# A change to a kernel

A Trainium2 kernel in raw Bass. Each change is traced through the code before it is run; then its result is given, and at the end why.

## The inputs

From the reference program:

~~~python
kernel_name = 'mk_adj_resnorm_d4_adj_r2_a13b54'
~~~

The reference program's inputs, by name, type and shape:

~~~text
x: float32 [4096, 128]
adj: float32 [4096, 4096]
L0_gnn_t: float32 [1]
L0_gnn_alpha: float32 [1]
L0_gnn_W: float32 [128, 128]
L0_gnn_b: float32 [128]
L1_gnn_W_msg: float32 [128, 128]
L1_gnn_b_msg: float32 [128]
L1_gnn_W_ih: float32 [384, 128]
L1_gnn_W_hh: float32 [384, 128]
L1_gnn_b_ih: float32 [384]
L1_gnn_b_hh: float32 [384]
L2_gnn_weight: float32 [128, 128]
L2_gnn_att_src: float32 [1, 4, 32]
L2_gnn_att_dst: float32 [1, 4, 32]
L2_gnn_bias: float32 [128]
L3_gnn_W: float32 [128, 128]
L3_gnn_B: float32 [128]
L3_gnn_mu: float32 [1]
L3_gnn_sigma: float32 [1]
~~~

## The kernel

This version passes the check below. Parts that the changes do not touch are left out, as marked.

~~~python
import concourse.bass as bass
from concourse import mybir
from contextlib import ExitStack
P = 128
N = 4096
F = 128
NT = N // P
CH = 512
NCH = N // CH
TPC = CH // P
TPB = 4
NBLK = NT // TPB
BW = TPB * CH
RING = 4
HEADS = 4
FO = F // HEADS
NTAU = 4
KEPT = NBLK // 2
EPS = 1e-5
CUTOFF = 0.5
TINY = 2.0 ** -60
W0T, WMT, WIT, WHT, W2T, W2N, W3N, WEND = 0, 128, 256, 640, 1024, 1152, 1280, 1408
C_BM, C_BI, C_BH, C_AD, C_AS, C_DG, CEND = 0, 1, 4, 7, 8, 9, 41
R_B0, R_B2, R_B3, R_AL, R_MU, R_SG, REND = 0, 128, 256, 384, 385, 386, 387
LN_EXP = "natural_log_exp_and_others"
HEAD_ORDER = (3, 2, 1, 0)
MASKED = 3
HALF = 2
ODD = NT // 2
PER_L0, PER_L1, PER_L2, PER_L3 = 23, 21, 17, 18
def half_masked(nt):
    return nt % 2 == 1
def masked_squares(nt):
    return sum(1 + half_masked(i) for i in range(nt + 1))
class Order:
    def __init__(self, eng, sem):
        self.eng, self.sem, self.base, self.k = eng, sem, 0, 0
    def step(self, ins):
        ins.then_inc(self.sem, 1)
        self.k += 1
    def settle(self):
        self.eng.wait_ge(self.sem, self.base + self.k)
    def enter(self, c, first, per):
        self.start, self.per = self.base + self.k, per
        self.base, self.k = self.start + (c - first) * per, 0
    def leave(self, iterations):
        assert self.k == self.per, (self.k, self.per)
        self.base, self.k = self.start + iterations * self.per, 0
def gnn_layers_kernel(nc, adjT, adj, x_nat, x_T, wpack, cpack, rpack, out):
    fp32 = mybir.dt.float32
    ALU = mybir.AluOpType
    ACT = mybir.ActivationFunctionType
    ctx = ExitStack()
    with ctx:
        def sb(name, shape):
            return ctx.enter_context(nc.sbuf_tensor(name, shape, fp32))
        def sem(name):
            return ctx.enter_context(nc.semaphore(name))
        xa = sb("xa", [P, N])
        xb = sb("xb", [P, N])
        xt = sb("xt", [P, N])
        gat = sb("gat", [P, N])
        ring = sb("ring", [P, RING, TPB, CH])
        work = sb("work", [P, 2 * NTAU * HEADS * CH])
        tau = work[:, 0:NTAU * HEADS * CH].rearrange("p (b h q) -> p b h q", b=NTAU, h=HEADS)
        tau2 = work[:, NTAU * HEADS * CH:].rearrange("p (b h q) -> p b h q", b=NTAU, h=HEADS)
        rowacc = work[:, 0:BW]
        inv = work[:, :].rearrange("p (s w) -> p s w", s=NBLK)
        kr = work[:, 0:KEPT * BW].rearrange("p (s w) -> p s w", s=KEPT)
        ky = work[:, KEPT * BW:].rearrange("p (s w) -> p s w", s=KEPT)
        s_dram = nc.dram_tensor("s_kept", (NCH * KEPT, P, BW), fp32).ap()
# ... lines 72 to 123 left out
        ps = ctx.enter_context(nc.psum_tensor("ps", [P, 8, CH], fp32))
        bank = [ps[:, i, :] for i in range(8)]
        def tiles(ap):
            return ap.rearrange("p (t f) -> p t f", t=TPC)
        def by_head(ap):
            return ap.rearrange("p (a f) -> p a f", f=FO)
        def chunk(c):
            return bass.ds(c * CH, CH)
        def sum_bank(c):
            return ps[:, bass.ds(c, 1), :].rearrange("p a q -> p (a q)")
        s_wp, s_cp, s_rp, s_xt, s_xt_rest = (sem("in_" + n) for n in ("weights", "columns", "rows", "xT", "xT_rest"))
        x_parts = (0, N // 8, N // 4, N // 2, N)
        s_xa = [sem(f"in_x_{i}") for i in range(RING)]
        blk_in = [sem(f"block_in_{s}") for s in range(RING)]
        s_ident, s_ones, s_bc_ps, s_bc, s_att, s_wd_ps, s_wd, s_consts, s_dt, s_dy0, s_dy1, s_dsig, s_sdg = (
            sem(n) for n in ("ident", "ones", "rows_spread", "rows_kept", "att_masked", "wd_product", "wd_kept",
                             "consts", "diag_cut", "diag_seed", "diag_inverse", "diag_s", "diag_kept"))
        dve_order, act_order = sem("dve_order"), sem("act_order")
        l0_mult, l0_sum, l0_fold, l0_acc_taken, l0_mixed, l0_deg, l0_proj, l0_var, l0_seed, l0_norm, l0_tr, \
            l0_xt_kept, l0_x_kept = (sem("l0_" + n) for n in (
                "block_multiplied", "block_summed", "rows_folded", "acc_taken", "mixed", "degree", "projected",
                "variance", "rstd_seed", "normed", "transposed", "xT_kept", "x_kept"))
        kp_cut, kp_seed, kp_inv, kp_s = (sem("kept_" + n) for n in ("cut", "seed", "inverse", "s"))
        kp_out = [sem(f"kept_stored_{j}") for j in range(KEPT)]
        kp_in = [sem(f"kept_loaded_{j}") for j in range(KEPT)]
        l1_mult, l1_acc_taken, l1_msg_ps, l1_msg, l1_rz, l1_n_ps, l1_gates, l1_npre, l1_n, l1_pre, l1_pre_tr, l1_var, \
            l1_seed, l1_norm, l1_tr, l1_xt, l1_xt_kept, l1_x_kept, l1_g_ps, l1_exps, l1_g = (
                sem("l1_" + n) for n in (
                    "block_multiplied", "acc_taken", "message_product", "message", "rz_products", "n_products", "gates",
                    "n_argument", "n", "residual", "residual_transposed", "variance", "rstd_seed", "normed",
                    "transposed", "xT_staged", "xT_kept", "x_kept", "g_products", "exps", "g_kept"))
        l2_d, l2_vnext, l2_v, l2_tau, l2_sq_g, l2_low, l2_mult, l2_acc_taken, l2_tail_tr, l2_var, l2_seed, l2_rstd, \
            l2_norm, l2_tr, l2_xt, l2_x_kept, l2_h_ps, l2_h = (sem("l2_" + n) for n in (
                "d_spread", "v_next", "v_live", "tau", "squared_pool", "low_complete", "tile_multiplied",
                "acc_taken", "tail_transposed", "variance", "rstd_seed", "rstd", "normed", "transposed",
                "xT_staged", "x_kept", "h_product", "h_kept"))
        l2_den_taken, l2_low_taken, l2_consts, l2_a_sq, l2_c_sq, l2_den_tr, l2_rden = (
            sem("l2_" + n) for n in ("denominators_taken", "low_taken", "constants", "a_squared", "c_squared",
                                     "denominators_transposed", "denominators_inverted"))
        s_sel = sem("selections")
        l3_diag, l3_rest_in = sem("l3_diagonal_part"), sem("l3_rest")
        l3_cut, l3_seed, l3_inv, l3_s, l3_mult, l3_acc_taken, l3_tr, l3_var, l3_rseed, l3_norm, l3_stored = (
            sem("l3_" + n) for n in ("cut", "seed", "inverse", "s", "block_multiplied", "acc_taken", "transposed",
                                     "variance", "rstd_seed", "normed", "stored"))
        def block_loaded(eng, layer, c, b):
            eng.wait_ge(blk_in[b % RING], 16 * (NBLK // RING * (layer * NCH + c) + b // RING + 1))
        block = ctx.enter_context(nc.Block())
        @block.sync
        def _(sp):
            def load(src, c, b):
                sp.dma_start(ring[:, b % RING, :, :].rearrange("p t q -> p (t q)"),
                             src[bass.ds(c * NBLK + b, 1)].rearrange("a p w -> (a p) w")).then_inc(blk_in[b % RING], 16)
            for b in range(RING):
                q = slice(x_parts[b], x_parts[b + 1])
                sp.dma_start(xa[:, q], x_nat[:, q]).then_inc(s_xa[b], 16)
                load(adjT, 0, b)
            sp.dma_start(rp[:, :], rpack).then_inc(s_rp, 16)
            sp.dma_start(cp[:, :], cpack).then_inc(s_cp, 16)
            sp.dma_start(wp[:, :], wpack).then_inc(s_wp, 16)
            def layer0(c, b):
                sp.wait_ge(l0_mult, c * NBLK + (b - RING + 1))
                sp.wait_ge(l0_sum, c * NBLK + (b - RING + 1))
                load(adjT, c, b)
            for b in range(RING, NBLK):
                layer0(0, b)
                if b == RING + 1:
                    sp.dma_start(xt[:, 0:2 * CH], x_T[:, 0:2 * CH]).then_inc(s_xt, 16)
            with sp.Fori(1, NCH) as c:
                for b in range(NBLK):
                    layer0(c, b)
            for b in range(RING):
                sp.wait_ge(l0_mult, NCH * NBLK - RING + b + 1)
                sp.wait_ge(l0_sum, NCH * NBLK - RING + b + 1)
                load(adjT, 0, b)
            def layer1(c, b):
                if b % 2:
                    sp.wait_ge(kp_cut, c * NBLK + (b - RING + 1))
                sp.wait_ge(l1_mult, c * NBLK + (b - RING + 1))
                load(adjT, c, b)
# ... lines 203 to 212 left out
            def layer2(c, b):
                sp.wait_ge(l2_mult, c * NT + (b - RING + 1) * TPB)
                load(adj, c, b)
            for b in range(RING, NBLK):
# ... lines 217 to 220 left out
            def load_r(c, j):
                sp.dma_start(ring[:, j, :, :].rearrange("p t q -> p (t q)"),
                             adjT[bass.ds(c * NBLK + 2 * j, 1)].rearrange("a p w -> (a p) w")).then_inc(blk_in[j], 16)
            def load_s(c, b):
                sp.dma_start(inv[:, b, :], s_dram[bass.ds(c * KEPT + b // 2, 1)].rearrange("a p w -> (a p) w"))\
                    .then_inc(kp_in[b // 2], 16)
            for j in range(RING):
                sp.wait_ge(l2_mult, NCH * NT - (RING - 1 - j) * TPB)
                load_r(0, j)
            for j in range(KEPT):
                sp.wait_ge(kp_out[j], 16 * NCH)
            sp.wait_ge(l2_mult, NCH * NT)
            for b in range(1, NBLK, 2):
                load_s(0, b)
            def layer3(c):
                for b in range(NBLK):
                    if b % 2 == 0:
                        sp.wait_ge(l3_inv, c * KEPT + (b // 2 + 1))
                        load_r(c + 1, b // 2)
                    else:
                        sp.wait_ge(l3_mult, c * NBLK + (b + 1))
                        load_s(c + 1, b)
            def store(c):
                sp.wait_ge(l3_norm, c + 1)
                sp.dma_start(out[:, chunk(c)], stage[:, :]).then_inc(l3_stored, 16)
# ... lines 246 to 253 left out
        def _(pool):
# ... lines 255 to 269 left out
            def square(c, first=False):
                for nt in range(NT):
                    k = 2 if half_masked(nt) else 3
                    pool.wait_ge(l2_tau, (c * NT + (nt + 1)) * HEADS)
                    if not (first and nt < NTAU):
                        pool.wait_ge(l2_mult, c * NT + (nt - NTAU + 1))
                    a = ring[:, nt // TPB % RING, nt % TPB, :]
                    nc.gpsimd.tensor_tensor(tau2[:, nt % NTAU, 0:k, :], tau[:, nt % NTAU, 0:k, :],
                                            a.unsqueeze(1).broadcast_to([P, k, CH]), ALU.mult).then_inc(l2_sq_g, 1)
            for j in range(KEPT):
                pool.wait_ge(kp_out[j], 16 * NCH)
# ... lines 281 to 283 left out
            def l3_rest(c, first=False):
                if not first:
                    pool.wait_ge(l3_var, c)
                at = sdg[:, bass.ds(c * TPC, TPC)].unsqueeze(2).broadcast_to([P, TPC, F])
                nc.gpsimd.tensor_tensor(tiles(t0[:, :]), tiles(xt[:, chunk(c)]), at, ALU.mult).then_inc(l3_diag, 1)
                pool.wait_ge(l3_diag, c + 1)
                nc.gpsimd.tensor_tensor(t1[:, :], t0[:, :], xb[:, chunk(c)], ALU.add).then_inc(l3_rest_in, 1)
# ... lines 291 to 297 left out
        def _(pe):
            mm = nc.tensor.matmul
            def transpose(dst, src_, done):
                for t in range(TPC):
                    last = nc.tensor.transpose(dst[:, t * P:(t + 1) * P], src_[:, t * P:(t + 1) * P], ident[:, :])
                last.then_inc(done, 1)
            def setup():
                pe.wait_ge(s_rp, 16)
                pe.wait_ge(s_ones, 1)
                mm(bank[1][:, 0:REND], ones[0:1, :], rp[0:1, :], start=True, stop=True).then_inc(s_bc_ps, 1)
                pe.wait_ge(s_wp, 16)
                pe.wait_ge(s_att, 1)
                mm(bank[2], wp[:, W2N:W2N + F], attd[:, :, :].rearrange("p h m -> p (h m)"), start=True, stop=True)
                mm(bank[3][:, 0:2 * HEADS], wp[:, W2N:W2N + F], atts[:, :], start=True, stop=True).then_inc(s_wd_ps, 1)
                pe.wait_ge(s_ident, 2)
            def products(layer, x, c, b, done):
                for t in range(TPB):
                    jt = b * TPB + t
                    last = mm(bank[0], x[:, jt * P:(jt + 1) * P], ring[:, b % RING, t, :],
                              start=(jt == 0), stop=(jt == NT - 1))
                last.then_inc(done, 1)
            def l0_degree(c):
                pe.wait_ge(l0_fold, c + 1)
                for t in range(TPC):
                    last = mm(bank[2][:, t:t + 1], rows[:, t * P:(t + 1) * P], ones[:, 0:1], start=True, stop=True)
                last.then_inc(l0_deg, 1)
            def l0_project(c):
                pe.wait_ge(l0_mixed, c + 1)
                for t in range(TPC):
                    last = mm(bank[1][:, t * P:(t + 1) * P], agg2[:, t * P:(t + 1) * P], wp[:, W0T:W0T + F],
                              start=True, stop=True)
                last.then_inc(l0_proj, 1)
            def l0_transpose(c, first):
                if not first:
                    pe.wait_ge(l0_xt_kept, c)
                pe.wait_ge(l0_norm, c + 1)
                transpose(bank[3], stage, l0_tr)
            def l0_chunk(c, tail, first_tail=False):
                for b in range(NBLK):
# ... lines 337 to 339 left out
                    if tail and b == 0:
                        pe.wait_ge(l0_acc_taken, c)
                    if not tail and b < RING:
                        pe.wait_ge(s_xa[b], 16)
                    products(0, xa, c, b, l0_mult)
                    if not tail and b == RING + 1:
                        setup()
                    if tail and b == 0:
# ... lines 348 to 356 left out
            def l2_spread(c, h, to):
                mm(to, wd[:, h, :], xt[:, chunk(c)], start=True, stop=True).then_inc(l2_d, 1)
            def l1_message(c, first):
                if not first:
                    pe.wait_ge(l1_g, c)
                pe.wait_ge(l1_acc_taken, c + 1)
                mm(bank[1], wp[:, WMT:WMT + F], agg[:, :], start=True, stop=True).then_inc(l1_msg_ps, 1)
            def l1_products(c):
                pe.wait_ge(l1_msg, c + 1)
                for g in range(2):
                    mm(bank[2 + g], wp[:, WIT + g * F:WIT + (g + 1) * F], t0[:, :], start=True, stop=False)
                    last = mm(bank[2 + g], wp[:, WHT + g * F:WHT + (g + 1) * F], xt[:, chunk(c)],
                              start=False, stop=True)
                last.then_inc(l1_rz, 1)
                mm(bank[4], wp[:, WIT + 2 * F:WIT + 3 * F], t0[:, :], start=True, stop=True)
                mm(bank[5], wp[:, WHT + 2 * F:WHT + 3 * F], xt[:, chunk(c)], start=True, stop=True)\
                    .then_inc(l1_n_ps, 1)
            def l1_transpose_residual(c):
                pe.wait_ge(l1_pre, c + 1)
                transpose(bank[6], pre, l1_pre_tr)
            def l1_transpose(c):
                pe.wait_ge(l1_norm, c + 1)
                transpose(bank[7], stage, l1_tr)
            def l1_attend(c):
                pe.wait_ge(l1_xt, c + 1)
                for t in range(TPC):
                    last = mm(bank[2][:, t * 2 * HEADS:(t + 1) * 2 * HEADS], stageT[:, t * P:(t + 1) * P], ws[:, :],
                              start=True, stop=True)
                for t in range(TPC):
                    last = mm(bank[1][:, t * P:(t + 1) * P], stageT[:, t * P:(t + 1) * P], wp[:, W2T:W2T + F],
                              start=True, stop=True)
                last.then_inc(l1_g_ps, 1)
# ... lines 389 to 425 left out
            l1_transpose_residual(NCH - 1)
            for h in range(2):
                pe.wait_ge(l2_vnext, h + 1)
                l2_spread(0, 2 + h, bank[4 + h])
            l1_transpose(NCH - 1)
            l1_attend(NCH - 1)
            def l2_tail_low(c):
                pe.wait_ge(l2_acc_taken, c + 1)
                for t in range(TPC):
                    at, q = t * (2 * FO + 2 * HEADS), slice(t * P, (t + 1) * P)
                    mm(bank[6][:, at:at + 2 * FO], low[:, q], sel_n, start=True, stop=True)
                    last = mm(bank[6][:, at + 2 * FO:at + 2 * FO + 2 * HEADS], agg2[:, q], sel_d,
                              start=True, stop=True)
                last.then_inc(l2_den_tr, 1)
            def l2_tail_numerators(c):
                pe.wait_ge(l2_rden, 2 * c + 2)
                transpose(bank[6], agg, l2_tail_tr)
            def l2_transpose(c):
                pe.wait_ge(l2_norm, c + 1)
                transpose(bank[6], stage, l2_tr)
            def l2_project(c):
                pe.wait_ge(l2_xt, c + 1)
                for t in range(TPC):
                    last = mm(bank[6][:, t * P:(t + 1) * P], stageT[:, t * P:(t + 1) * P], wp[:, W3N:W3N + F],
                              start=True, stop=True)
                last.then_inc(l2_h_ps, 1)
            def l2_den(c, nt, tail):
                flags = dict(start=(nt == 0), stop=(nt == NT - 1))
                slot = nt % NTAU
                if tail and nt == 0:
                    pe.wait_ge(l2_den_taken, c)
                pe.wait_ge(l2_tau, (c * NT + (nt + 1)) * HEADS)
                for h in range(HALF):
                    mm(bank[5][h * FO:h * FO + 1, :], en[:, nt, h:h + 1], tau[:, slot, h, :], **flags)
                mm(bank[5][HALF * FO:HALF * FO + 2, :], wd_h[:, nt, :], tau[:, slot, HALF, :], **flags)
                mm(bank[5][MASKED * FO:MASKED * FO + 3, :], wd_m[:, nt, :], tau[:, slot, MASKED, :],
                   start=(nt == 0), stop=False)
            def l2_low_sums(c, nt, tail):
                slot, a = nt % NTAU, ring[:, nt // TPB % RING, nt % TPB, :]
                g_m = gat[:, nt * P + MASKED * FO:nt * P + (MASKED + 1) * FO]
                flags = dict(start=(nt == 0), stop=(nt == NT - 1))
                if tail and nt == 0:
                    pe.wait_ge(l2_low_taken, c)
                pe.wait_ge(l2_c_sq, c * masked_squares(NT - 1) + masked_squares(nt))
                mm(bank[7][0:FO, :], g_m, tau2[:, slot, MASKED, :], **flags)
                if half_masked(nt):
                    pe.wait_ge(l2_a_sq, c * NT + (nt + 1))
                    mm(bank[7][FO:2 * FO, :], g_m, a_sq[slot][:, :], **flags)
                    mm(bank[7][2 * FO:3 * FO, :], neg_h[:, nt // 2 * FO:(nt // 2 + 1) * FO], tau2[:, slot, HALF, :],
                       start=False, stop=(nt == NT - 1))
                else:
                    pe.wait_ge(l2_a_sq, c * NT + (nt + 2))
                    mm(bank[7][FO:2 * FO, :], g_m, a_sq[slot][:, :], **flags)
                    after = nt + 1
                    mm(bank[7][2 * FO:3 * FO, :], gat[:, after * P + HALF * FO:after * P + (HALF + 1) * FO],
                       a_sq[after % NTAU][:, :], start=(nt == 0), stop=False)
                last = mm(bank[5][MASKED * FO:MASKED * FO + 3, :], wd_a[:, nt, :], a, start=False, stop=(nt == NT - 1))
                if nt == NT - 1:
                    last.then_inc(l2_low, 1)
            def l2_num(c, nt, tail):
                flags = dict(start=(nt == 0), stop=(nt == NT - 1))
                slot = nt % NTAU
                if tail and nt == 0:
                    pe.wait_ge(l2_acc_taken, c)
                pe.wait_ge(l2_sq_g, c * NT + (nt + 1))
                for h in range(HEADS):
                    if h == MASKED:
                        g = wg[:, nt * FO:(nt + 1) * FO]
                    elif h == HALF and half_masked(nt):
                        g = wg_h[:, nt // 2 * FO:(nt // 2 + 1) * FO]
                    else:
                        g = gat[:, nt * P + h * FO:nt * P + (h + 1) * FO]
                    last = mm(bank[4][h * FO:(h + 1) * FO, :], g, tau2[:, slot, h, :], **flags)
                last.then_inc(l2_mult, 1)
            def l2_chunk(c, tail, prepare):
                for nt in range(NT):
                    l2_den(c, nt, tail)
                    l2_low_sums(c, nt, tail)
                    l2_num(c, nt, tail)
                    if tail and nt == 2:
                        l2_tail_low(c - 1)
                    if tail and nt == 6:
                        l2_tail_numerators(c - 1)
                    if tail and nt == 16:
                        l2_transpose(c - 1)
                    if tail and nt == 18:
                        l2_project(c - 1)
                    if prepare and nt in (21, 23, 25, 27):
                        if tail and nt == 21:
                            pe.wait_ge(l2_h, c)
                        pe.wait_ge(l2_vnext, (c + 1) * HEADS + (nt - 21) // 2)
                        l2_spread(c + 1, (nt - 21) // 2, bank[6])
            pe.wait_ge(l1_xt_kept, NCH)
            pe.wait_ge(l2_consts, 1)
            pe.wait_ge(s_sel, 1)
            l2_chunk(0, tail=False, prepare=True)
            for c in range(1, NCH - 1):
                l2_chunk(c, tail=True, prepare=True)
            l2_chunk(NCH - 1, tail=True, prepare=False)
            l2_tail_low(NCH - 1)
            l2_tail_numerators(NCH - 1)
            l2_transpose(NCH - 1)
            l2_project(NCH - 1)
            def l3_transpose(c):
                pe.wait_ge(l3_acc_taken, c + 1)
                transpose(bank[0], agg, l3_tr)
            def l3_chunk(c, tail):
                for b in range(NBLK):
                    if b % 2:
                        pe.wait_ge(kp_in[b // 2], 16 * (c + 1))
                    else:
                        pe.wait_ge(l3_s, c * KEPT + (b // 2 + 1))
                    for t in range(TPB):
                        jt = b * TPB + t
                        last = mm(sum_bank(c), xt[:, jt * P:(jt + 1) * P], inv[:, b, t * CH:(t + 1) * CH],
                                  start=(jt == 0), stop=(jt == NT - 1))
                    last.then_inc(l3_mult, 1)
                    if tail and b == 1:
                        l3_transpose(c - 1)
            pe.wait_ge(l2_h, NCH)
            l3_chunk(0, tail=False)
            with pe.Fori(1, NCH) as c:
                l3_chunk(c, tail=True)
            l3_transpose(NCH - 1)
        @block.scalar
        def _(act):
            o = Order(act, act_order)
            fn = nc.scalar.activation
            act.preload_act_table_set(LN_EXP)
            act.wait_ge(s_bc_ps, 1)
            fn(bc[:, :], bank[1][:, 0:REND], ACT.Copy).then_inc(s_bc, 1)
            act.wait_ge(s_wd_ps, 1)
            fn(wd[:, :, :].rearrange("p h m -> p (h m)"), bank[2], ACT.Copy).then_inc(s_wd, 1)
            fn(ws[:, :], bank[3][:, 0:2 * HEADS], ACT.Copy).then_inc(s_wd, 1)
            act.dma_start(xt[:, 2 * CH:], x_T[:, 2 * CH:]).then_inc(s_xt_rest, 16)
            act.wait_ge(s_consts, 1)
# ... lines 562 to 569 left out
            def rstd_seed(c, var, seed):
                act.wait_ge(var, c + 1)
                o.step(fn(lg[:, :], ve[:, :], ACT.Ln))
                o.settle()
                fn(y0[:, :], lg[:, :], ACT.Exp, scale=-0.5).then_inc(seed, 1)
            def l0_take(c, first=False):
                act.wait_ge(l0_mult, (c + 1) * NBLK)
                if not first:
                    act.wait_ge(l0_mixed, c)
                fn(agg[:, :], bank[0], ACT.Copy, scale=bc[:, R_AL:R_AL + 1]).then_inc(l0_acc_taken, 1)
            def l0_keep_xt(c):
                act.wait_ge(l0_tr, c + 1)
                fn(xt[:, chunk(c)], bank[3], ACT.Copy).then_inc(l0_xt_kept, 1)
# ... lines 583 to 591 left out
            def kept_seed(c, j, fresh=False):
                act.wait_ge(kp_cut, c * NBLK + 2 * (j + 1))
                if not fresh:
                    act.wait_ge(kp_out[j], c * 16)
                o.step(fn(ky[:, j, :], kr[:, j, :], ACT.Ln, bias=tinyc))
                o.settle()
                fn(ky[:, j, :], ky[:, j, :], ACT.Exp, scale=-1.0).then_inc(kp_seed, 1)
            def kept_square(c, j):
                act.wait_ge(kp_inv, c * KEPT + (j + 1))
                o.step(fn(ky[:, j, :], ky[:, j, :], ACT.Square, bias=rmu))
            def kept_exp(c, j):
                o.settle()
                fn(ky[:, j, :], ky[:, j, :], ACT.Exp, scale=nk).then_inc(kp_s, 1)
            def kept_sense(c, j):
                kept_square(c, j)
                kept_exp(c, j)
            def kept_store(c, j):
                act.wait_ge(kp_s, c * KEPT + (j + 1))
                act.dma_start(s_dram[bass.ds(c * KEPT + j, 1)].rearrange("a p w -> (a p) w"), ky[:, j, :])\
                    .then_inc(kp_out[j], 16)
            def l2_exp(c, h, source, first=False):
                act.wait_ge(l2_d, c * HEADS + (h + 1))
                if h == 0 and not first:
                    act.wait_ge(l2_v, c * HEADS)
                fn(vnext[:, h, :], source, ACT.Exp, scale=0.8).then_inc(l2_vnext, 1)
            def l1_relu(c):
                act.wait_ge(l1_msg_ps, c + 1)
                fn(t0[:, :], bank[1], ACT.Relu, bias=cp[:, C_BM:C_BM + 1]).then_inc(l1_msg, 1)
            def l1_gate(c):
                act.wait_ge(l1_rz, c + 1)
                fn(t1[:, :], bank[2], ACT.Sigmoid, bias=br).then_inc(l1_gates, 1)
                fn(t2[:, :], bank[3], ACT.Sigmoid, bias=bz).then_inc(l1_gates, 1)
            def l1_candidate(c):
                act.wait_ge(l1_npre, c + 1)
                fn(t3[:, :], agg2[:, :], ACT.Tanh, bias=cp[:, C_BI + 2:C_BI + 3]).then_inc(l1_n, 1)
                act.preload_act_table_set(LN_EXP)
            def l1_stage_xt(c, first=False):
                act.wait_ge(l1_tr, c + 1)
                if not first:
                    act.wait_ge(l1_xt_kept, c)
                fn(stageT[:, :], bank[7], ACT.Copy).then_inc(l1_xt, 1)
            def l1_exp(c):
                act.wait_ge(l1_g_ps, c + 1)
                at = bass.ds(c * TPC, TPC)
                both = bank[2][:, 0:2 * TPC * HEADS].rearrange("p (t k) -> p t k", t=TPC)
                fn(en[:, at, :], both[:, :, 0:HEADS], ACT.Exp).then_inc(l1_exps, 1)
                fn(wn[:, at, :], both[:, :, 0:HEADS], ACT.Exp, scale=-0.8).then_inc(l1_exps, 1)
                fn(vm[:, at, :], both[:, :, HEADS:], ACT.Exp, scale=0.8).then_inc(l1_exps, 1)
            def l1_chunk(c, first_tail=False):
                act.wait_ge(l1_mult, c * NBLK)
                fn(agg[:, :], bank[0], ACT.Copy).then_inc(l1_acc_taken, 1)
                if not first_tail:
                    l1_exp(c - 2)
                kept_sense(c - 1, 2)
# ... lines 646 to 670 left out
            kept_sense(0, 1)
            kept_seed(0, 3, fresh=True)
            kept_store(0, 1)
            l1_chunk(1, first_tail=True)
            with act.Fori(2, NCH) as c:
                o.enter(c, 2, 2 * KEPT + 1)
                l1_chunk(c)
            o.leave(NCH - 2)
            act.wait_ge(l1_mult, NCH * NBLK)
            fn(agg[:, :], bank[0], ACT.Copy).then_inc(l1_acc_taken, 1)
            l1_exp(NCH - 2)
            l1_relu(NCH - 1)
            kept_sense(NCH - 1, 2)
            kept_store(NCH - 1, 2)
            l1_gate(NCH - 1)
            l1_candidate(NCH - 1)
            for h in range(2):
                l2_exp(0, h, bank[4 + h], first=True)
            for h in range(2):
                l2_exp(0, 2 + h, bank[4 + h], first=True)
            rstd_seed(NCH - 1, l1_var, l1_seed)
            kept_sense(NCH - 1, 3)
            kept_store(NCH - 1, 3)
            l1_stage_xt(NCH - 1)
            l1_exp(NCH - 1)
            def l2_live(c, first=False):
                for i, h in enumerate(HEAD_ORDER):
                    if not first:
                        act.wait_ge(l2_tau, (c * NT - 1) * HEADS + (i + 1))
                    if i == 0:
                        act.wait_ge(l2_vnext, (c + 1) * HEADS)
                    fn(bank[h], vnext[:, h, :], ACT.Copy).then_inc(l2_v, 1)
            def l2_take(c):
                act.wait_ge(l2_low, c + 1)
                fn(agg2[:, :], bank[5], ACT.Copy).then_inc(l2_den_taken, 1)
                fn(low[:, :], bank[7], ACT.Copy).then_inc(l2_low_taken, 1)
                act.wait_ge(l2_mult, (c + 1) * NT)
                fn(agg[:, :], bank[4], ACT.Copy).then_inc(l2_acc_taken, 1)
            def l2_normalise(c):
                act.wait_ge(l2_rstd, c + 1)
                for t in range(TPC):
                    last = fn(stage[:, t * P:(t + 1) * P], pre[:, t * P:(t + 1) * P], ACT.Identity,
                              scale=rs[:, t:t + 1], bias=nm[:, t:t + 1])
                last.then_inc(l2_norm, 1)
            def l2_keep_x(c):
                act.wait_ge(l2_norm, c + 1)
                fn(xb[:, chunk(c)], stage[:, :], ACT.Copy).then_inc(l2_x_kept, 1)
            def l2_keep_xt(c):
                act.wait_ge(l2_tr, c + 1)
                fn(stageT[:, :], bank[6], ACT.Copy).then_inc(l2_xt, 1)
            def l2_square_a(c, nt, first):
                if nt % TPB == 0:
                    block_loaded(act, 2, c, nt // TPB)
                if not (first and nt < NTAU):
                    act.wait_ge(l2_mult, c * NT + (nt - NTAU + 1))
                fn(a_sq[nt % NTAU][:, :], ring[:, nt // TPB % RING, nt % TPB, :], ACT.Square).then_inc(l2_a_sq, 1)
            def l2_square_masked(c, nt):
                slot = nt % NTAU
                act.wait_ge(l2_tau, (c * NT + nt) * HEADS + 1)
                fn(tau2[:, slot, MASKED, :], tau[:, slot, MASKED, :], ACT.Square).then_inc(l2_c_sq, 1)
                if half_masked(nt):
                    act.wait_ge(l2_tau, (c * NT + nt) * HEADS + 2)
                    fn(tau2[:, slot, HALF, :], tau[:, slot, HALF, :], ACT.Square).then_inc(l2_c_sq, 1)
            def l2_chunk(c, tail, prepare, first=False):
                l2_square_a(c, 0, first)
                for nt in range(NT):
                    if prepare and nt == NT - 1:
                        l2_live(c + 1)
                    l2_square_masked(c, nt)
                    if tail and nt == 0:
                        l2_take(c - 1)
                    if nt < NT - 1:
                        l2_square_a(c, nt + 1, first)
                    if tail and nt == 12:
                        rstd_seed(c - 1, l2_var, l2_seed)
                    if tail and nt == 15:
                        l2_normalise(c - 1)
                    if tail and nt == 16:
                        l2_keep_x(c - 1)
                    if tail and nt == 17:
                        l2_keep_xt(c - 1)
                    if prepare and nt in (23, 25, 27, 29):
                        l2_exp(c + 1, (nt - 23) // 2, bank[6])
            act.wait_ge(l1_g, NCH)
            l2_live(0, first=True)
            for j in range(KEPT):
                act.wait_ge(kp_out[j], 16 * NCH)
            l2_chunk(0, tail=False, prepare=True, first=True)
            with act.Fori(1, NCH - 1) as c:
                o.enter(c, 1, 1)
                l2_chunk(c, tail=True, prepare=True)
            o.leave(NCH - 2)
            l2_chunk(NCH - 1, tail=True, prepare=False)
            def seed(c, b, fresh=False):
                y = inv[:, b % NBLK, :]
                act.wait_ge(l3_cut, c * KEPT + (b // 2 + 1))
                if not fresh:
                    act.wait_ge(l3_mult, c * NBLK + (b - NBLK + 1))
                o.step(fn(y, ring[:, b // 2 % RING, :, :].rearrange("p t q -> p (t q)"), ACT.Ln, bias=tinyc))
                o.settle()
                fn(y, y, ACT.Exp, scale=-1.0).then_inc(l3_seed, 1)
            def sense(c, b):
                y = inv[:, b % NBLK, :]
                act.wait_ge(l3_inv, c * KEPT + (b // 2 + 1))
                o.step(fn(y, y, ACT.Square, bias=rmu))
                o.settle()
                fn(y, y, ACT.Exp, scale=nk).then_inc(l3_s, 1)
            def l3_take(c, first=False):
                act.wait_ge(l3_mult, (c + 1) * NBLK)
                fn(agg[:, :], sum_bank(c), ACT.Copy).then_inc(l3_acc_taken, 1)
            def l3_chunk(c, tail, begin=0, first=False, last=False):
                for b in range(begin, NBLK, 2):
                    if not (last and b == NBLK - 2):
                        seed(c, b + 2, fresh=first and b + 2 < NBLK)
                    sense(c, b)
                    if tail and b == 0:
                        l3_take(c - 1)
                    if tail and b == 4:
                        rstd_seed(c - 1, l3_var, l3_rseed)
            l2_take(NCH - 1)
            seed(0, 0, fresh=True)
            seed(0, 2, fresh=True)
            sense(0, 0)
            rstd_seed(NCH - 1, l2_var, l2_seed)
            l2_normalise(NCH - 1)
            l2_keep_x(NCH - 1)
            l2_keep_xt(NCH - 1)
            l3_chunk(0, tail=False, begin=2, first=True)
            with act.Fori(1, NCH - 1) as c:
                o.enter(c, 1, 2 * KEPT + 1)
                l3_chunk(c, tail=True)
            o.leave(NCH - 2)
            l3_chunk(NCH - 1, tail=True, last=True)
            l3_take(NCH - 1)
            rstd_seed(NCH - 1, l3_var, l3_rseed)
        @block.vector
        def _(dve):
            o = Order(dve, dve_order)
            v = nc.vector
            def step(ins):
                o.step(ins)
            def then(ins):
                o.step(ins)
                o.settle()
            def setup():
                then(v.memset(attd[:, :, :], 0.0))
                step(v.memset(atts[:, :], 0.0))
                then(v.memset(tinyc, TINY))
                dve.wait_ge(s_cp, 16)
                dve.wait_ge(s_ones, 1)
                for h in range(HEADS):
                    q = slice(h * FO, (h + 1) * FO)
                    step(v.tensor_scalar(attd[q, h, :], ones[q, :], cp[q, C_AD:C_AD + 1], None, ALU.mult))
                    step(v.tensor_copy(atts[q, h:h + 1], cp[q, C_AS:C_AS + 1]))
                    step(v.tensor_copy(atts[q, HEADS + h:HEADS + h + 1], cp[q, C_AD:C_AD + 1]))
                o.settle()
                step(v.tensor_tensor(br, cp[:, C_BI:C_BI + 1], cp[:, C_BH:C_BH + 1], ALU.add))
# ... lines 828 to 844 left out
            def variance(src, done):
                for t in range(TPC):
                    step(v.bn_stats(st[:, t, :], src[:, t * P:(t + 1) * P]))
                o.settle()
                me, qe, mo, qo = (st[:, :, i] for i in (1, 2, 4, 5))
                dif, dif2, q = (mv[:, i, :] for i in (1, 2, 3))
                step(v.tensor_tensor(msum, me, mo, ALU.add))
                step(v.tensor_tensor(q, qe, qo, ALU.add))
                then(v.tensor_tensor(dif, me, mo, ALU.subtract))
                step(v.tensor_scalar(q, q, 1.0 / F, EPS, ALU.mult, ALU.add))
                then(v.scalar_tensor_tensor(out=dif2, in0=dif, scalar=0.25, in1=dif, op0=ALU.mult, op1=ALU.mult))
                v.tensor_tensor(ve[:, :], q, dif2, ALU.add).then_inc(done, 1)
            def rstd(seeded, c, done=None):
# ... lines 858 to 865 left out
                if done is None:
                    then(ins)
                else:
                    ins.then_inc(done, 1)
            def normalise(src, done):
                for t in range(TPC):
                    last = v.tensor_scalar(stage[:, t * P:(t + 1) * P], src[:, t * P:(t + 1) * P],
                                           rs[:, t:t + 1], nm[:, t:t + 1], ALU.mult, ALU.add)
                last.then_inc(done, 1)
            def l0_mix(c):
                dve.wait_ge(l0_acc_taken, c + 1)
                v.scalar_tensor_tensor(out=agg2[:, :], in0=xt[:, chunk(c)], scalar=oma, in1=agg[:, :],
                                       op0=ALU.mult, op1=ALU.add).then_inc(l0_mixed, 1)
# ... lines 879 to 894 left out
            def l0_finish(c, first=False):
                rstd(l0_seed, c)
                if not first:
                    dve.wait_ge(l0_x_kept, c)
                    dve.wait_ge(l0_tr, c)
                normalise(pre, l0_norm)
            def l0_chunk(c, tail, first_tail=False):
                for b in range(NBLK):
                    block_loaded(dve, 0, c, b)
                    src = ring[:, b % RING, :, :].rearrange("p t q -> p (t q)")
                    if b == 0:
                        if tail:
                            dve.wait_ge(l0_fold, c)
                        v.tensor_copy(rowacc, src).then_inc(l0_sum, 1)
                    else:
                        dve.wait_ge(l0_sum, c * NBLK + b)
                        v.tensor_tensor(rowacc, rowacc, src, ALU.add).then_inc(l0_sum, 1)
                    if not tail and b == RING + 1:
                        setup()
                    if tail and b == 0:
# ... lines 915 to 932 left out
            def l1_argument(c):
                dve.wait_ge(l1_gates, 2 * c + 1)
                dve.wait_ge(l1_n_ps, c + 1)
                then(v.scalar_tensor_tensor(out=pre[:, :], in0=bank[5], scalar=cp[:, C_BH + 2:C_BH + 3], in1=t1[:, :],
                                            op0=ALU.add, op1=ALU.mult))
                v.tensor_tensor(agg2[:, :], pre[:, :], bank[4], ALU.add).then_inc(l1_npre, 1)
            def l1_residual(c):
                dve.wait_ge(l1_n, c + 1)
                dve.wait_ge(l1_npre, c + 1)
                then(v.tensor_tensor(pre[:, :], xt[:, chunk(c)], t3[:, :], ALU.subtract))
                then(v.tensor_tensor(pre[:, :], pre[:, :], t2[:, :], ALU.mult))
                then(v.tensor_tensor(pre[:, :], pre[:, :], t3[:, :], ALU.add))
                v.tensor_tensor(pre[:, :], pre[:, :], xt[:, chunk(c)], ALU.add).then_inc(l1_pre, 1)
            def l1_variance(c):
                dve.wait_ge(l1_pre_tr, c + 1)
                variance(bank[6], l1_var)
            def l1_finish(c, first=False):
                rstd(l1_seed, c)
                if not first:
                    dve.wait_ge(l1_x_kept, c)
                    dve.wait_ge(l1_tr, c)
                normalise(bank[6], l1_norm)
            def l1_attend(c):
                dve.wait_ge(l1_exps, 3 * c + 3)
                es = en[:, :, :].rearrange("p t h -> p (t h)")[:, bass.ds(c * TPC * HEADS, TPC * HEADS)]
                v.tensor_tensor(by_head(gat[:, chunk(c)]), by_head(bank[1]),
                                es.unsqueeze(2).broadcast_to([P, TPC * HEADS, FO]), ALU.mult).then_inc(l1_g, 1)
            def kept_cut(c, j, fresh=False):
                block_loaded(dve, 1, c, 2 * j + 1)
                if not fresh:
                    dve.wait_ge(kp_inv, c * KEPT + (j - KEPT + 1))
                a = ring[:, (2 * j + 1) % RING, :, :].rearrange("p t q -> p (t q)")
                v.scalar_tensor_tensor(out=kr[:, j, :], in0=a, scalar=CUTOFF, in1=a, op0=ALU.is_lt,
                                       op1=ALU.mult).then_inc(kp_cut, NBLK // KEPT)
            def kept_refine(c, j):
                dve.wait_ge(kp_seed, c * KEPT + (j + 1))
                then(v.tensor_tensor(kr[:, j, :], kr[:, j, :], ky[:, j, :], ALU.mult))
                v.scalar_tensor_tensor(out=ky[:, j, :], in0=kr[:, j, :], scalar=2.0, in1=ky[:, j, :],
                                       op0=ALU.subtract, op1=ALU.mult).then_inc(kp_inv, 1)
            def l1_chunk(c, kept=True, first_tail=False):
                if kept:
                    kept_cut(c, 0)
                if not first_tail:
                    l1_attend(c - 2)
                kept_refine(c - 1, 3)
# ... lines 978 to 1013 left out
            with dve.Fori(2, NCH) as c:
                o.enter(c, 2, PER_L1)
                l1_chunk(c)
            o.leave(NCH - 2)
            l1_chunk(NCH, kept=False)
            l1_attend(NCH - 1)
            def l2_invert(c):
                dve.wait_ge(l2_den_tr, c + 1)
                sums = bank[6][:, 0:TPC * (2 * FO + 2 * HEADS)].rearrange("p (t k) -> p t k", t=TPC)
                at = vm[:, bass.ds(c * TPC, TPC), :]
                step(v.tensor_tensor(dsum[:, :, :], at, sums[:, :, 2 * FO + HEADS:], ALU.mult))
                v.tensor_tensor(dv[:, :, :].rearrange("p t (h f) -> p t h f", f=FO),
                                sums[:, :, 0:2 * FO].rearrange("p t (h f) -> p t h f", f=FO),
                                at[:, :, HALF:].unsqueeze(3).broadcast_to([P, TPC, 2, FO]), ALU.mult)\
                    .then_inc(l2_rden, 1)
                o.settle()
                then(v.tensor_tensor(dsum[:, :, :], dsum[:, :, :], sums[:, :, 2 * FO:2 * FO + HEADS], ALU.add))
                v.reciprocal(rden[:, :], dsum[:, :, :].rearrange("p t h -> p (t h)")).then_inc(l2_rden, 1)
            def l2_combine(c):
                dve.wait_ge(l2_tail_tr, c + 1)
                dve.wait_ge(l2_rden, 2 * c + 2)
                masked = tiles(bank[6])[:, :, HALF * FO:]
                then(v.tensor_tensor(masked, masked, dv[:, :, :], ALU.add))
                then(v.tensor_tensor(by_head(bank[6]), by_head(bank[6]),
                                     rden[:, :].unsqueeze(2).broadcast_to([P, TPC * HEADS, FO]), ALU.mult))
                then(v.tensor_tensor(pre[:, :], bank[6], xa[:, chunk(c)], ALU.add))
                variance(pre, l2_var)
            def l2_keep_h(c):
                dve.wait_ge(l2_h_ps, c + 1)
                v.tensor_tensor(tiles(xt[:, chunk(c)]), tiles(bank[6]),
                                bc[:, R_B3:R_B3 + F].unsqueeze(1).broadcast_to([P, TPC, F]), ALU.add)\
                    .then_inc(l2_h, 1)
            def l2_chunk(c, tail, first=False):
                for nt in range(NT):
                    if nt % TPB == 0:
                        block_loaded(dve, 2, c, nt // TPB)
                    if not (first and nt < NTAU):
                        dve.wait_ge(l2_mult, c * NT + (nt - NTAU + 1))
                    a = ring[:, nt // TPB % RING, nt % TPB, :]
                    for i, h in enumerate(HEAD_ORDER):
                        if nt == 0:
                            dve.wait_ge(l2_v, c * HEADS + (i + 1))
                        v.scalar_tensor_tensor(out=tau[:, nt % NTAU, h, :], in0=bank[h], scalar=wn[:, nt, h:h + 1],
                                               in1=a, op1=ALU.mult,
                                               op0=ALU.is_lt if h == MASKED or h == HALF and half_masked(nt)
                                               else ALU.max).then_inc(l2_tau, 1)
                    if tail and nt == 6:
                        l2_invert(c - 1)
                    if tail and nt == 11:
                        l2_combine(c - 1)
                    if tail and nt == 14:
                        rstd(l2_seed, c - 1, l2_rstd)
                    if tail and nt == 20:
                        l2_keep_h(c - 1)
            def l2_weights():
                heads = gat[:, :].rearrange("p (t f) -> p t f", f=P)
                odd = heads[:, 1:NT:2, HALF * FO:(HALF + 1) * FO]
                e_m, w_m = en[:, :, MASKED:MASKED + 1], wn[:, :, MASKED:MASKED + 1]
                e_h, w_h = en[:, 1:NT:2, HALF:HALF + 1], wn[:, 1:NT:2, HALF:HALF + 1]
                v.memset(wd_h[:, 0:NT:2, 1:2], 0.0).then_inc(l2_consts, 1)
                v.tensor_copy(wd_h[:, 0:NT:2, 0:1], en[:, 0:NT:2, HALF:HALF + 1]).then_inc(l2_consts, 1)
                v.tensor_tensor(wd_h[:, 1:NT:2, 0:1], e_h, w_h, ALU.mult).then_inc(l2_consts, 1)
                v.tensor_scalar(wd_h[:, 1:NT:2, 1:2], e_h, -1.0, None, ALU.mult).then_inc(l2_consts, 1)
                v.tensor_tensor(wd_m[:, :, 0:1], e_m, w_m, ALU.mult).then_inc(l2_consts, 1)
                v.tensor_scalar(wd_m[:, :, 1:2], e_m, -1.0, None, ALU.mult).then_inc(l2_consts, 1)
                v.memset(wd_m[:, :, 2:3], 0.0).then_inc(l2_consts, 1)
                v.memset(wd_a[:, :, 0:1], 0.0).then_inc(l2_consts, 1)
                v.tensor_copy(wd_a[:, :, 1:2], e_m).then_inc(l2_consts, 1)
                v.memset(wd_a[:, 0:NT:2, 2:3], 0.0).then_inc(l2_consts, 1)
                v.tensor_copy(wd_a[:, 1:NT:2, 2:3], e_h).then_inc(l2_consts, 1)
                v.memset(bank[5], 0.0).then_inc(l2_consts, 1)
                v.memset(bank[7], 0.0).then_inc(l2_consts, 1)
                v.tensor_tensor(wg.rearrange("p (t f) -> p t f", f=FO), heads[:, :, MASKED * FO:],
                                     w_m.broadcast_to([P, NT, FO]), ALU.mult).then_inc(l2_consts, 1)
                v.tensor_scalar(neg_h.rearrange("p (t f) -> p t f", f=FO), odd, -1.0, None, ALU.mult).then_inc(l2_consts, 1)
                v.tensor_tensor(wg_h[:, :].rearrange("p (t f) -> p t f", f=FO), odd,
                                     w_h.broadcast_to([P, ODD, FO]), ALU.mult).then_inc(l2_consts, 1)
            dve.wait_ge(l1_g, NCH)
            l2_weights()
# ... lines 1093 to 1099 left out
            def cut(c, j):
                dve.wait_ge(blk_in[j % RING], 16 * (3 * NCH * NBLK // RING + c + j // RING + 1))
                r = ring[:, j % RING, :, :].rearrange("p t q -> p (t q)")
                v.scalar_tensor_tensor(out=r, in0=r, scalar=CUTOFF, in1=r, op0=ALU.is_lt, op1=ALU.mult)\
                    .then_inc(l3_cut, 1)
            def refine(c, j):
                r, y = ring[:, j, :, :].rearrange("p t q -> p (t q)"), inv[:, 2 * j, :]
                dve.wait_ge(l3_seed, c * KEPT + (j + 1))
                then(v.tensor_tensor(r, r, y, ALU.mult))
                v.scalar_tensor_tensor(out=y, in0=r, scalar=2.0, in1=y, op0=ALU.subtract, op1=ALU.mult)\
                    .then_inc(l3_inv, 1)
            def l3_residual(c, first=False):
                dve.wait_ge(l3_tr, c + 1)
                dve.wait_ge(l3_rest_in, c + 1)
                if not first:
                    dve.wait_ge(l3_norm, c)
                then(v.tensor_tensor(pre[:, :], t1[:, :], bank[0], ALU.add))
                variance(pre, l3_var)
            def l3_finish(c, first=False):
                rstd(l3_rseed, c)
                if not first:
                    dve.wait_ge(l3_stored, 16 * c)
                normalise(pre, l3_norm)
            def l3_chunk(c, tail, begin=0, first_tail=False, last=False):
                for j in range(begin, NBLK - KEPT):
                    refine(c, j)
                    if not (last and j >= NBLK - KEPT - 2):
                        cut(c, j + 2)
                    if tail and j == 2:
                        l3_residual(c - 1, first_tail)
                    if tail and j == 3:
                        l3_finish(c - 1, first_tail)
# ... lines 1132 to 1149 left out
            l3_finish(NCH - 1)
    return nc
_INS = ['adjT', 'adj', 'x_nat', 'x_T', 'wpack', 'cpack', 'rpack']
def kernel(**inputs):
# ... lines 1154 to 1176 left out
    for name in _INS:
        v = _np.ascontiguousarray(arrays[name])
        dram[f"in_{name}_dram"] = v
        args.append(nc.dram_tensor(f"in_{name}_dram", v.shape, _mybir.dt.from_np(v.dtype), kind="ExternalInput").ap())
    args.append(nc.dram_tensor("out_0_dram", (P, N), _mybir.dt.from_np(_np.dtype('float32')), kind="ExternalOutput").ap())
    gnn_layers_kernel(nc, *args)
    r = _run(nc, [dram], core_ids=[0])
    return r.results[0]["out_0_dram"].reshape(P, NT, F).transpose(1, 0, 2).reshape(N, F)
~~~

## The check

Each version is built for the chip and then run in the instruction-level simulator with its race detector on. The run must end, and the outputs must be finite and agree with the reference within bounds. A version can fail by a data race, a semaphore race, a deadlock, NaN or inf, wrong values, a read of memory that it has not written, or a refusal by the build. The simulator fills memory that was never written with NaN and refuses most reads of bytes that still belong to an earlier tile.

## Change 1, to the kernel above

~~~diff
--- before.py
+++ after.py
@@ -32,6 +32,8 @@
     return nt % 2 == 1
 def masked_squares(nt):
     return sum(1 + half_masked(i) for i in range(nt + 1))
+def squares_before(nt):
+    return masked_squares(nt - 1) if nt > 0 else -sum(1 + half_masked(i) for i in range(nt, 0))
 class Order:
     def __init__(self, eng, sem):
         self.eng, self.sem, self.base, self.k = eng, sem, 0, 0
@@ -157,8 +159,8 @@
                 "d_spread", "v_next", "v_live", "tau", "squared_pool", "low_complete", "tile_multiplied",
                 "acc_taken", "tail_transposed", "variance", "rstd_seed", "rstd", "normed", "transposed",
                 "xT_staged", "x_kept", "h_product", "h_kept"))
-        l2_den_taken, l2_low_taken, l2_consts, l2_a_sq, l2_c_sq, l2_den_tr, l2_rden = (
-            sem("l2_" + n) for n in ("denominators_taken", "low_taken", "constants", "a_squared", "c_squared",
+        l2_den_read, l2_den_taken, l2_low_taken, l2_consts, l2_a_sq, l2_c_sq, l2_den_tr, l2_rden = (
+            sem("l2_" + n) for n in ("denominators_read", "denominators_taken", "low_taken", "constants", "a_squared", "c_squared",
                                      "denominators_transposed", "denominators_inverted"))
         s_sel = sem("selections")
         l3_diag, l3_rest_in = sem("l3_diagonal_part"), sem("l3_rest")
@@ -459,7 +461,7 @@
                     mm(bank[5][h * FO:h * FO + 1, :], en[:, nt, h:h + 1], tau[:, slot, h, :], **flags)
                 mm(bank[5][HALF * FO:HALF * FO + 2, :], wd_h[:, nt, :], tau[:, slot, HALF, :], **flags)
                 mm(bank[5][MASKED * FO:MASKED * FO + 3, :], wd_m[:, nt, :], tau[:, slot, MASKED, :],
-                   start=(nt == 0), stop=False)
+                   start=(nt == 0), stop=False).then_inc(l2_den_read, 1)
             def l2_low_sums(c, nt, tail):
                 slot, a = nt % NTAU, ring[:, nt // TPB % RING, nt % TPB, :]
                 g_m = gat[:, nt * P + MASKED * FO:nt * P + (MASKED + 1) * FO]
@@ -501,7 +503,10 @@
                 for nt in range(NT):
                     l2_den(c, nt, tail)
                     l2_low_sums(c, nt, tail)
-                    l2_num(c, nt, tail)
+                    if nt > 0:
+                        l2_num(c, nt - 1, tail)
+                    elif tail:
+                        l2_num(c - 1, NT - 1, tail)
                     if tail and nt == 2:
                         l2_tail_low(c - 1)
                     if tail and nt == 6:
@@ -522,6 +527,7 @@
             for c in range(1, NCH - 1):
                 l2_chunk(c, tail=True, prepare=True)
             l2_chunk(NCH - 1, tail=True, prepare=False)
+            l2_num(NCH - 1, NT - 1, True)
             l2_tail_low(NCH - 1)
             l2_tail_numerators(NCH - 1)
             l2_transpose(NCH - 1)
@@ -704,6 +710,7 @@
                 act.wait_ge(l2_low, c + 1)
                 fn(agg2[:, :], bank[5], ACT.Copy).then_inc(l2_den_taken, 1)
                 fn(low[:, :], bank[7], ACT.Copy).then_inc(l2_low_taken, 1)
+            def l2_take_numerators(c):
                 act.wait_ge(l2_mult, (c + 1) * NT)
                 fn(agg[:, :], bank[4], ACT.Copy).then_inc(l2_acc_taken, 1)
             def l2_normalise(c):
@@ -741,6 +748,8 @@
                         l2_take(c - 1)
                     if nt < NT - 1:
                         l2_square_a(c, nt + 1, first)
+                    if tail and nt == 0:
+                        l2_take_numerators(c - 1)
                     if tail and nt == 12:
                         rstd_seed(c - 1, l2_var, l2_seed)
                     if tail and nt == 15:
@@ -788,6 +797,7 @@
                     if tail and b == 4:
                         rstd_seed(c - 1, l3_var, l3_rseed)
             l2_take(NCH - 1)
+            l2_take_numerators(NCH - 1)
             seed(0, 0, fresh=True)
             seed(0, 2, fresh=True)
             sense(0, 0)
@@ -1047,12 +1057,16 @@
                 for nt in range(NT):
                     if nt % TPB == 0:
                         block_loaded(dve, 2, c, nt // TPB)
-                    if not (first and nt < NTAU):
-                        dve.wait_ge(l2_mult, c * NT + (nt - NTAU + 1))
+                    free = not (first and nt < NTAU)
+                    if free:
+                        dve.wait_ge(l2_den_read, c * NT + (nt - NTAU + 1))
+                        dve.wait_ge(l2_c_sq, c * masked_squares(NT - 1) + squares_before(nt - NTAU + 1))
                     a = ring[:, nt // TPB % RING, nt % TPB, :]
                     for i, h in enumerate(HEAD_ORDER):
                         if nt == 0:
                             dve.wait_ge(l2_v, c * HEADS + (i + 1))
+                        if free and i == 1:
+                            dve.wait_ge(l2_sq_g, c * NT + (nt - NTAU + 1))
                         v.scalar_tensor_tensor(out=tau[:, nt % NTAU, h, :], in0=bank[h], scalar=wn[:, nt, h:h + 1],
                                                in1=a, op1=ALU.mult,
                                                op0=ALU.is_lt if h == MASKED or h == HALF and half_masked(nt)
~~~

### Trace

1. Hunks in order.
- `squares_before(nt)`: new count helper on `masked_squares`.
- `l2_den_read`: new semaphore.
- `l2_den`: its last matmul (bank 5, reads `tau[:, slot, MASKED, :]`) increments it.
- PE `l2_chunk`: `l2_num` runs one tile late. At nt = 0 of a tail chunk it is `l2_num(c - 1, NT - 1, tail)`, and one trailing `l2_num(NCH - 1, NT - 1, True)` is added.
- ACT: `l2_take` is split. `l2_take_numerators` (bank 4 to `agg`) now follows `l2_square_a(c, 1)`, and follows `l2_take(NCH - 1)` at the end.
- DVE: the `l2_mult` wait before `tau` writes becomes waits on `l2_den_read`, `l2_c_sq`, and, before the second head, `l2_sq_g`.

2. Semaphore total and legality. The printed names give about 113 semaphores with the new one, against the 256 on the core, of which some are reserved. `l2_den_read` is incremented once per tile, by PE only, and reaches 256. No operand changes shape, bank or partition.

3. Are the counts of `squares_before` right? Odd tiles give 2 squares and even tiles 1, so `masked_squares(31)` = 48. DVE at nt needs the squares of tile nt-4.
- nt = 4: `squares_before(1)` = `masked_squares(0)` = 1, tile 0 done.
- nt = 7: `squares_before(4)` = `masked_squares(3)` = 6, tiles 0 to 3.
- nt = 31: `squares_before(28)` = 42, tiles 0 to 27.
- nt = 0, chunk c: `range(-3, 0)`; Python gives -3 % 2 = 1, -2 % 2 = 0, -1 % 2 = 1, hence -(2+1+2) = -5. 48c-5 means tiles through 28 of chunk c-1.
- nt = 1: -(1+2) = -3, through 29. nt = 2: -2, through 30. nt = 3: empty sum, 0, through 31.
Every one is the slot's former tile. In chunk 0, `free` is false for nt < 4, so no negative threshold is formed.

4. Can DVE overwrite a `tau` slot that is still being read? Readers of tile nt-4 are PE `l2_den` (all heads), ACT `l2_square_masked` (head 3, and 2 on odd tiles) and Pool `square` (heads 0 to k-1, k = 2 or 3). `l2_num` reads `tau2` only. Before head 3 DVE waits `l2_den_read` for tile nt-4; its matmul is the last of `l2_den`, and the Trainium skill's TensorEngine page states that matmuls finish in program order. The `l2_cq`-style count from step 3 (its name is `l2_c_sq`) covers ACT. Pool never reads head 3, and `if free and i == 1` waits `l2_sq_g` before head 2. The sequence 3, 2, 1, 0 in `HEAD_ORDER` makes that placement sufficient.

5. What did the removed DVE wait order for others? Formerly `l2_tau` of tile nt implied `l2_num(nt-4)`, which protected `tau2`. Does ACT now write `tau2[:, slot, MASKED, :]` too early? `l2_square_masked(c, nt)` waits only `l2_tau`, but ACT has already passed `act.wait_ge(l2_mult, c * NT + (nt - NTAU + 1))` in `l2_square_a(c, nt)`, issued an iteration before. For nt = 0 it is the call heading the chunk: threshold 32c-3, so tile 28 is multiplied. Tile 5 in chunk 0: threshold 2, tile 1 multiplied, slot 1 free. The HALF write on odd tiles is behind the same wait. Pool keeps its own `l2_mult` wait. That wait covers `a_sq` as well: `l2_low_sums` of the even tile before and of the tile itself both precede the tile's `l2_num` on PE.

6. Ring blocks: `layer2(c, b)` waits `l2_mult >= 32c + 4(b-3)`. `l2_num(nt)` follows `l2_low_sums(nt)` and the waits on ACT's, Pool's and DVE's results for nt, so a delayed count only delays the load. Does DVE need a block whose load is held? Block 4 needs `l2_mult` 4, that is `l2_num(3)`, which PE issues after `l2_low_sums(4)`. `l2_den(4)` needs `tau` of tile 4, which needs block 4 in ring slot 0. This would be a cycle if slot 0 is what block 4 occupies and tile 3 is in it.

7. Step 6 needs its numbers. Block 4 holds tiles 16 to 19, not tile 4; tile 4 is in block 1, slot 1. The load of block 4 waits for tile 3's products, which PE issues at nt = 4, twelve tiles before tile 16 is needed. The suspected cycle does not exist.

8. Does PE wait on something ACT gates behind a later `l2_num`? Even nt: `l2_low_sums` waits `l2_a_sq` nt+2, so `l2_square_a(nt+1)`, which waits for `l2_num(nt-3)`. PE has already issued `l2_num(nt-2)`. Slack is one tile. Pool `square(nt)` wants `l2_num(nt-4)`, also issued.

9. Chunk boundary, c = 1. PE: den(0,31), low(0,31), num(0,30), den(1,0), low(1,0), num(0,31), den(1,1), low(1,1), num(1,0). ACT: `l2_square_a(1, 0)` (29 multiplied), square_masked(1,0), `l2_take(0)` (waits `l2_low` 1, met by low(0,31)), `l2_square_a(1, 1)` (waits 30, met by num(0,29)), then `l2_take_numerators(0)` (waits 32). den(1,0) gets `l2_den_taken`; low(1,0) gets `l2_low_taken`, c_sq 49 and `l2_a_sq` 34, all before ACT blocks on 32. num(0,31) then issues. num(1,0) waits `l2_acc_taken` 1, which ACT now gives. Closed by the placement after `l2_square_a(c, nt + 1, first)`.

10. PSUM at the boundary. Bank 5 is read by ACT after `l2_low`, and den(1,0) waits `l2_den_taken`. Bank 7 likewise. num(0,31) writes bank 4 only. Bank 4 is read after `l2_mult` 32, and its next `start` matmul is behind `l2_acc_taken`. The interleaving opens no second group in bank 4. Banks 0 to 3: `l2_live` waits for tile 31's `l2_tau` per head; DVE's next read waits `l2_v`.

11. Tail chain in a middle chunk: `l2_tail_low` at nt = 2 waits `l2_acc_taken`, given in ACT's iteration 0. DVE 6 inverts, PE 6 transposes, DVE 11 combines, ACT 12 seeds, DVE 14, ACT 15, PE 16, ACT 17, PE 18, DVE 20. ACT's iteration 12 passes `l2_square_a(13)`, needing num(9), issued at PE 10; iteration 15 needs num(12). No link waits on a later tile. Spreads at 21 to 27: PE 23 waits for ACT 23, which needs num(20), already issued.

12. Layer 2 to layer 3. The last num(7,31) brings `l2_mult` to 256 before `l2_tail_low(7)`. `load_s` into `work` waits 256, and ACT's `seed(0, 0)` follows `l2_take_numerators(NCH - 1)`, also 256. `load_r` thresholds 244 to 256 free ring blocks 4 to 7. PE's layer 3 follows `l2_h`. Some DVE and Pool transition lines are left out.

13. Weighing. No fault was found. The riskiest new access is ACT's write of `tau2[:, slot, MASKED, :]` now that `l2_tau` no longer implies the products; `act.wait_ge(l2_mult, c * NT + (nt - NTAU + 1))` in `l2_square_a` closes it. The forecast is a pass, with residual doubt on unseen lines and on the register expressions of the added DVE waits.

Verdict before the run: it passes the check (chance of passing: 92 in 100).

### Result

The version passed the check. It also gave the right result on a Trainium2 chip.

## Why change 1 passed

A near version deadlocked:

~~~text
DeadlockException: Deadlock detected!
simulate(): machine quiescent with 42 timeline(s) still parked — deadlock:
  core 0 I-1901: parked on SemWait { wait: SyncWait { sync_type: semaphore, id: 196, ant_name: Some("l2_a_squared"), wait_mode: sem_ge_imm, wait_value: Some(34), wait_reg: None }, receive_overhead_ns: 29 }
  core 0 I-6431: parked on SemWait { wait: SyncWait { sync_type: semaphore, id: 180, ant_name: Some("l2_tile_multiplied"), wait_mode: sem_ge_reg, wait_value: None, wait_reg: Some("Activation_tmp_6415") }, receive_overhead_ns: 8 }
[cut]
~~~

From that version to this one:

~~~diff
--- before.py
+++ after.py
@@ -711,4 +711,5 @@
                 fn(agg2[:, :], bank[5], ACT.Copy).then_inc(l2_den_taken, 1)
                 fn(low[:, :], bank[7], ACT.Copy).then_inc(l2_low_taken, 1)
+            def l2_take_numerators(c):
                 act.wait_ge(l2_mult, (c + 1) * NT)
                 fn(agg[:, :], bank[4], ACT.Copy).then_inc(l2_acc_taken, 1)
@@ -748,4 +749,6 @@
                     if nt < NT - 1:
                         l2_square_a(c, nt + 1, first)
+                    if tail and nt == 0:
+                        l2_take_numerators(c - 1)
                     if tail and nt == 12:
                         rstd_seed(c - 1, l2_var, l2_seed)
@@ -795,4 +798,5 @@
                         rstd_seed(c - 1, l3_var, l3_rseed)
             l2_take(NCH - 1)
+            l2_take_numerators(NCH - 1)
             seed(0, 0, fresh=True)
             seed(0, 2, fresh=True)
~~~

The change could most easily have broken at the chunk boundary. At c = 1, nt = 0, PE issues `l2_den(1, 0)`, then `l2_low_sums(1, 0)`, and only then `l2_num(0, 31)`. The low sums wait for `l2_a_sq` at 1*32 + 0 + 2 = 34, the increment of `l2_square_a(1, 1)`.

In the near version `l2_take(0)` also held `act.wait_ge(l2_mult, (c + 1) * NT)`, which is 32, and it stood before `l2_square_a(c, nt + 1, first)`. The 32nd increment comes from `l2_num(0, 31)`, so ACT waited for PE while PE waited for ACT. The message gives `l2_a_squared` with value 34 at I-1901 and `l2_tile_multiplied` with register `Activation_tmp_6415` at I-6431. The pair is likely these two waits, since I-1901's engine and the register's value are not printed.

Here the wait sits in `l2_take_numerators`, called after `l2_square_a(1, 1)`. That square needs only `l2_mult` 30, met by `l2_num(0, 29)`. `l2_take(0)` still releases banks 5 and 7 first, through `l2_den_taken` and `l2_low_taken`.

The rule comes from the code: each engine meets its waits in program order, so no wait may precede an increment that its own producer needs. The original kernel issued `l2_num(0, 31)` before PE's chunk 1, which broke the cycle.

The trace in hindsight. The forecast was right. Step 9 decided it: it traces PE's and ACT's order at the boundary with 29, 30, 32, 34 and 49, all of which recount correctly, and closes the very cycle of the near version.

Step 6 is false in "which needs block 4 in ring slot 0": tile 4 lies in block 1, slot 1. Step 7 corrects this.

Step 2's "about 113" recounts to 114 printed semaphores. Step 13 ranks the `tau2` write riskiest. That write is closed as step 5 says, but the near run shows the boundary order was the sharper risk.

Step 12 leaves the DVE and Pool transition lines open as left out. The pass settles them, and the register waits of step 13, for the simulator; the chip's right result was reported separately.

To carry over. When one engine's work is deferred past a loop boundary, list every wait on its increment and check that none stands, on the waiting engine, before an increment the deferring engine needs first. A combined copy-out helper may then need splitting by which product each half waits for.
